# A change to a kernel

A Trainium2 kernel in raw Bass. Each change is traced through the code before it is run; then its result is given, and at the end why.

## The inputs

From the reference program:

~~~python
kernel_name = 'mk_adaln_d1_jaxref_r8_c0910b'
_drawn_inputs = setup_inputs
def setup_inputs(seed: int=0):
    np.random.seed(seed)
    _w = jnp.asarray
    def _L0_attn_setup():
        import jax, jax.numpy as jnp
        import numpy as np
        NUM_HEADS = 16
        BASE = 10000.0
        def _rope(t, cos_t, sin_t):
            k_max = t.shape[-1] // 2
            tr = t.reshape(*t.shape[:-1], k_max, 2)
            x0, x1 = (tr[..., 0], tr[..., 1])
            out = jnp.stack([cos_t * x0 - sin_t * x1, sin_t * x0 + cos_t * x1], axis=-1)
            return out.reshape(t.shape)
        key = jax.random.key(seed)
        ks = jax.random.split(key, 5)
        b, n, c = (4, 512, 128)
        return {'x': jax.random.normal(ks[0], (b, n, c), jnp.float32), 'W_qk': jax.random.normal(ks[1], (2 * c, c), jnp.float32) * 0.02, 'b_qk': jax.random.normal(ks[2], (2 * c,), jnp.float32) * 0.02, 'lepe_w': jax.random.normal(ks[3], (c, 1, 3), jnp.float32) * 0.1, 'lepe_b': jax.random.normal(ks[4], (c,), jnp.float32) * 0.02}
    _L0_attn_in = _L0_attn_setup()
    def _L0_ffn_setup():
        import jax, jax.numpy as jnp
        import numpy as np
        B, N, DIM = (2, 256, 128)
        HEADS, DIM_HEAD, EXPERTS = (8, 64, 8)
        SCALE = DIM_HEAD ** (-0.5)
        key = jax.random.key(seed)
        ks = jax.random.split(key, 6)
        dim_inner = HEADS * DIM_HEAD
        return {'x': jax.random.normal(ks[0], (B, N, DIM), jnp.float32), 'w_q': jax.random.normal(ks[1], (DIM, dim_inner), jnp.float32) * 0.02, 'w_k': jax.random.normal(ks[2], (DIM, dim_inner), jnp.float32) * 0.02, 'w_gate': jax.random.normal(ks[3], (DIM, HEADS * EXPERTS), jnp.float32) * 0.02, 'value_experts': jax.random.normal(ks[4], (EXPERTS, HEADS, DIM, DIM_HEAD), jnp.float32) * 0.02, 'output_experts': jax.random.normal(ks[5], (EXPERTS, HEADS, DIM_HEAD, DIM), jnp.float32) * 0.02}
    _L0_ffn_in = _L0_ffn_setup()
    _L0_c = _w((lambda *s: np.random.randn(*s).astype(np.float32) * 0.05)(4, 128))
    _L0_wmod = _w((lambda *s: np.random.randn(*s).astype(np.float32) * 0.05)(128, 6 * 128) * 128 ** (-0.5))
    _d = {'L0_attn_x': _L0_attn_in['x'], 'L0_attn_W_qk': _L0_attn_in['W_qk'], 'L0_attn_b_qk': _L0_attn_in['b_qk'], 'L0_attn_lepe_w': _L0_attn_in['lepe_w'], 'L0_attn_lepe_b': _L0_attn_in['lepe_b'], 'L0_ffn_w_q': _L0_ffn_in['w_q'], 'L0_ffn_w_k': _L0_ffn_in['w_k'], 'L0_ffn_w_gate': _L0_ffn_in['w_gate'], 'L0_ffn_value_experts': _L0_ffn_in['value_experts'], 'L0_ffn_output_experts': _L0_ffn_in['output_experts'], 'L0_c': _L0_c, 'L0_wmod': _L0_wmod}
    _x0 = _d['L0_attn_x']
    _d['L0_attn_x'] = jax.random.normal(jax.random.fold_in(jax.random.key(seed), 1), (4, 1024, 128), dtype=_x0.dtype)
    del _x0
    return _d
def setup_inputs(seed=0):
    import zlib
    import numpy as np
    out = dict(_drawn_inputs(seed))
    spreads = {}
    factors = {'L0_attn_W_qk': 8.0,
     'L0_attn_b_qk': 24.395,
     'L0_attn_lepe_b': 8.0,
     'L0_ffn_w_q': 8.0,
     'L0_ffn_w_k': 8.0,
     'L0_ffn_w_gate': 8.0,
     'L0_ffn_value_experts': 8.0,
     'L0_ffn_output_experts': 8.0}
    for name, (base, spread) in spreads.items():
        noise = np.random.default_rng([zlib.crc32(name.encode()), seed]).standard_normal(out[name].shape)
        drawn = base * np.exp(spread * noise) if base else spread * noise
        out[name] = jnp.asarray(drawn.astype(out[name].dtype))
    for name, factor in factors.items():
        out[name] = (out[name] * factor).astype(out[name].dtype)
    return out
~~~

## The kernel

This version passes the check below. Parts that the changes do not touch are left out, as marked.

~~~python
from contextlib import ExitStack
import numpy as np
import concourse.bass as bass
from concourse import mybir
B, N, C = 4, 1024, 128
T = N // 128
LH = 16
LD = C // LH
H, K, E = 8, 64, 8
HP = H // 2
EC = E * K // 128
SCALE = float(K) ** -0.5
EPS = 1e-5
MASKED = -1e30
SATURATED = 17.0
MOD_SA, MOD_CA, MOD_GA, MOD_SB, MOD_CB, MOD_GB = range(6)
CONSTS = {"ident": C, "rot": C, "rot_t": C, "same_head": C, "head_of": LH, "rank": E, "expert_of": EC,
          "causal": 128, "causal_t": 128, "row_of": H * 128}
KEPT = 7
CONST_AT = {n: sum(list(CONSTS.values())[:i]) for i, n in enumerate(CONSTS)}
MAX_ORDER = [4, 0, 5, 1, 6, 2, 7, 3]
KEY_ORDER = [0, 4, 1, 5, 2, 6, 3, 7]
HEAD_ORDER = [(what, n) for what, ns in (
    ("max", (0, 1)), ("values", (0, 1)), ("score", (0,)), ("values", (2,)), ("score", (1,)),
    ("max", (2, 3)), ("score", (2,)), ("values", (3,)), ("score", (3,)),
    ("max", (4, 5)), ("values", (4,)), ("score", (4, 5)),
    ("max", (6, 7)), ("values", (5,)), ("score", (6, 7)), ("row", (0,)), ("values", (6, 7)),
) for n in ns]
PROJECTED = [2, 3, 5, 7, 8, 8, 8, 8, 8]
VALUES_MAX = [(t, e) for t in (5, 6) for e in (1, 3, 5, 7)]
P_AT = [128 * (T * j - j * (j - 1) // 2) for j in range(T + 1)]
SMALL_LOADS = 10
DVE_STEPS = 48
def adaln_block(nc, x, w_qk_t, b_q, b_k, lepe_w, lepe_b, w_q, w_k, w_gate, v_exp, o_exp, c_t, w_mod, consts, out):
    f32, bf16, u32, f32r = mybir.dt.float32, mybir.dt.bfloat16, mybir.dt.uint32, mybir.dt.float32r
    ALU, ACT, AX = mybir.AluOpType, mybir.ActivationFunctionType, mybir.AxisListType
    ctx = ExitStack()
    with ctx:
        def sb(name, shape, dt=f32):
            return ctx.enter_context(nc.sbuf_tensor(name, shape, dt))
        per_batch = {}
        def sem(name, per=0):
            made = ctx.enter_context(nc.semaphore(name))
            per_batch[id(made)] = per
            return made
        def own(h):
            return slice(K * (h % 2), K * (h % 2) + K)
        def other(h):
            return own(h + 1)
        def tiles(ap, w=C):
            return ap.rearrange("p (t c) -> p t c", c=w)
        small_loaded = sem("small_loaded")
# ... lines 53 to 64 left out
        hT_ready = sem("hT_ready", 1)
        h2T_ready = sem("h2T_ready", 1)
        hn_ps = sem("hn_ps", 1)
        hn_ready = sem("hn_ready", 1)
        q_ps = sem("q_ps", 1)
        k_ps = sem("k_ps", 1)
        qmin_ready = sem("qmin_ready", 1)
        kmin_ready = sem("kmin_ready", 1)
        qexp_ready = sem("qexp_ready", 1)
        kexp_ready = sem("kexp_ready", 1)
        qT_ready = sem("qT_ready", 1)
        k_ready = sem("k_ready", 1)
        conv_mid = sem("conv_mid", 1)
        conv_ready = sem("conv_ready", 1)
# ... lines 79 to 104 left out
        max_ready = sem("max_ready", T * H)
        maxrow_ps = sem("maxrow_ps", H)
        maxrow_ready = sem("maxrow_ready", H)
        maxrow_in = sem("maxrow_in", 16 * H)
# ... lines 109 to 134 left out
        def const(name, rows=128):
            at, tensor = CONST_AT[name], cst
            if at >= kept:
                at, tensor = at - kept, cst_once
            return tensor[0:rows, at:at + CONSTS[name]]
        ident = const("ident")
        wqk_sb = sb("wqk_sb", [C, 2 * C])
        bq_sb, bk_sb = sb("bq_sb", [C, 1]), sb("bk_sb", [1, C])
        bq1_sb = sb("bq1_sb", [C, 1])
        lw_sb, lb_sb = sb("lw_sb", [C, 3]), sb("lb_sb", [C, 1])
        wq_sb, wk_sb = sb("wq_sb", [C, H * K]), sb("wk_sb", [C, H * K])
        wg_sb = sb("wg_sb", [C, H * E])
        v_w = sb("v_w", [C, E, H * K])
        o_w = sb("o_w", [128, H * EC, C])
        cT_sb, sig_sb, silu_sb = sb("cT_sb", [C, B]), sb("sig_sb", [C, B]), sb("silu_sb", [C, B])
# ... lines 150 to 163 left out
        conv, ke, qe, qT, kn = (spare[:, i * N:(i + 1) * N] for i in range(3, 8))
# ... lines 165 to 171 left out
        hn = v_flat[:, 0:T * (C + 1)].rearrange("p (t c) -> p t c", c=C + 1)
# ... lines 173 to 181 left out
        def wmod_view(m):
            return wmod_sb[:, m * C:(m + 1) * C]
# ... lines 184 to 189 left out
        m8, mrow = sb("m8", [128, 2, T]), sb("mrow", [T, 2, 128], f32r)
        rden = sb("rden", [128, 2, 4])
        PS = ctx.enter_context(nc.psum_tensor("PS", [128, 8 * 512], f32))
        def bank(i, n=1):
            return PS[:, i * 512:(i + n) * 512]
        def max_slot(h, t):
            return bank(4 if h == 0 else 1, 2) if t >= 4 else bank(6 if h == 0 else 0)
        block = ctx.enter_context(nc.Block())
        class Counts:
            def __init__(self, eng, first=0):
                self.eng, self.held, self.start = eng, None, {}
                self.ahead = 0
                self.target = eng.alloc_register(f"{eng.engine.name}_target")
                for per in sorted({p for p in per_batch.values() if p}):
                    self.start[per] = eng.alloc_register(f"{eng.engine.name}_start_{per}")
                    eng.reg_mov(self.start[per], first * per)
# ... lines 206 to 213 left out
            def next_batch(self):
                self.held = None
                for per, register in self.start.items():
                    self.eng.reg_add(register, register, per)
# ... lines 218 to 252 left out
            def deviations():
                for k in range(2):
                    pool.wait_ge(var_ready, upto(var_ready, k + 1))
                    nc.gpsimd.tensor_tensor(rstd[:], ve[:], half_sb[:], ALU.pow).then_inc(rstd_ready, 1)
# ... lines 257 to 265 left out
            def keep_x1():
                pool.wait_ge(x1_ready, upto(x1_ready, 1))
                pool.sem_inc(wait_carried, 1)
                nc.gpsimd.tensor_copy(x1_sb[:], x1_next).then_inc(x1_kept, 1)
# ... lines 270 to 297 left out
        def _(act):
            act.wait_ge(small_loaded, 16 * SMALL_LOADS)
            nc.scalar.activation(sig_sb[:], cT_sb[:], ACT.Exp, scale=-1.0).then_inc(silu_exp_ready, 1)
            act.wait_ge(setup_ready, 1)
            upto = Counts(act)
            def modulated():
                act.wait_ge(xnT_ps, upto(xnT_ps, 1))
                act.wait_ge(mod_picked, upto(mod_picked, 1))
                nc.scalar.activation(hT[:, 1:N + 1], bank(0, 2), ACT.Identity,
                                                      scale=modb[:, MOD_CA:MOD_CA + 1],
                                                      bias=modb[:, MOD_SA:MOD_SA + 1]).then_inc(hT_ready, 1)
                act.wait_ge(hT_ready, upto(hT_ready, 1))
                nc.scalar.activation(conv[:], hT[:, 1:N + 1], ACT.Identity,
                                                      scale=lw_sb[:, 1:2], bias=lb_sb[:]).then_inc(conv_mid, 1)
            def exp_keys():
                act.wait_ge(kmin_ready, upto(kmin_ready, 1))
                nc.scalar.activation(ke, ke, ACT.Exp).then_inc(kexp_ready, 1)
            def exp_queries():
                act.wait_ge(qmin_ready, upto(qmin_ready, 1))
                nc.scalar.activation(qe, qe, ACT.Exp).then_inc(qexp_ready, 1)
            def modulated_2():
                act.wait_ge(xnT_ps, upto(xnT_ps, 2))
                nc.scalar.activation(h2T[:], bank(6, 2), ACT.Identity,
                                                       scale=modb[:, MOD_CB:MOD_CB + 1],
                                                       bias=modb[:, MOD_SB:MOD_SB + 1]).then_inc(h2T_ready, 1)
            def double(h):
                act.wait_ge(oT_ps, upto(oT_ps, h // 2 + 1))
                if h >= 4:
                    act.wait_ge(z_ready, upto(z_ready, EC * (h - 3)))
                src = bank(2, 2)[K * (h % 2):K * (h % 2 + 1)]
                nc.scalar.activation(oT[0:K, h % 4, :], src, ACT.Copy)
                nc.scalar.activation(oT[K:2 * K, h % 4, :], src, ACT.Copy).then_inc(oT_ready, 1)
            def batch(last):
                def upper_parts(h, step):
                    q, k = qk[own(h), 0, h // 2, :], qk[own(h), 1, h // 2, :]
                    if step == 0:
                        if h >= 3:
                            act.wait_ge(score_ps, upto(score_ps, T * (h - 2)))
                        nc.scalar.activation(q_hl[own(h), h % 3, :], q, ACT.Copy).then_inc(q_hi_ready, 1)
                    elif step == 1:
                        nc.scalar.activation(k_hh[own(h), h % 3, :], k, ACT.Copy).then_inc(k_hi_ready, 1)
                    else:
                        nc.scalar.activation(k_hh[other(h), h % 3, :], k, ACT.Copy).then_inc(k_hh_ready, 1)
                def projected(t):
                    act.wait_ge(proj_ps, upto(proj_ps, t + 1))
                    nc.scalar.activation(qk[:, t % 2, t // 2, :], bank(4 + 2 * (t % 2), 2),
                                         ACT.Copy).then_inc(proj_ready, 1)
                projected(0)
                projected(1)
                act.wait_ge(top_ready, upto(top_ready, 1))
                nc.scalar.activation(gate[:], top[:], ACT.Exp, scale=-1.0).then_inc(topexp_ready, 1)
                act.wait_ge(out_stored, upto(out_stored, 0))
                for t in range(T):
                    act.wait_ge(val_ps, upto(val_ps, E * t + 1))
                    nc.scalar.activation(v_sb[:, t, :, 0:K], tiles(bank(E * t % 4), K), ACT.Copy).then_inc(val_first, 1)
                    for n in range(*PROJECTED[t:t + 2]):
                        projected(n)
                    if t == 1:
                        act.wait_ge(proj_ready, upto(proj_ready, 2))
                    if t in (1, 2):
                        for step in range(3):
                            upper_parts(t - 1, step)
                act.wait_ge(proj_ready, upto(proj_ready, 2 * HP))
                act.wait_ge(x1_kept, upto(x1_kept, 1))
                for h in range(H):
                    if h >= 2:
                        act.wait_ge(av_ps, upto(av_ps, 2 * (h - 1)))
                    for n, j in enumerate(KEY_ORDER):
                        act.wait_ge(score_ps, upto(score_ps, T * h + n + 1))
                        src = bank(3, 2)[:, 128 * j:N] if j < 4 else bank(5)[:, 128 * (j - 4):512]
                        nc.scalar.activation(p_sb[:, h % 2, P_AT[j]:P_AT[j + 1]], src, ACT.Exp,
                                             scale=SCALE).then_inc(prob_ready, 1)
                        if n in (1, 3, 5) and h + 2 < H:
                            upper_parts(h + 2, n // 2)
                        if h == H - 1 and n == 1:
                            act.wait_ge(selT_ps, upto(selT_ps, 1))
                            nc.scalar.activation(selT[:], bank(0, 2)[0:H], ACT.Copy).then_inc(selT_ready, 1)
                for what in (double, 0), (double, 1), modulated, (double, 2), (double, 3), exp_keys, exp_queries, \
                        (double, 4), (double, 5), (double, 6), (double, 7), modulated_2:
                    if isinstance(what, tuple):
                        what[0](what[1])
                    elif not last:
                        upto.ahead = 1
                        what()
                        upto.ahead = 0
                act.wait_ge(z_used, upto(z_used, H * EC))
                act.wait_ge(gb_ready, upto(gb_ready, 1))
                nc.scalar.activation(yT, bank(0, 2), ACT.Copy, scale=gb_sb[:]).then_inc(yT_ready, 1)
                upto.next_batch()
            modulated()
            exp_keys()
            exp_queries()
            modulated_2()
            with act.Fori(0, B - 1):
                batch(False)
            batch(True)
        @block.vector
        def _(dve):
# ... lines 396 to 399 left out
            def link0(ins):
                steps[0] += 1
                ins.then_inc(dve_step, 1)
                dve.wait_ge(dve_step, steps[0])
# ... lines 404 to 413 left out
            dve.wait_ge(small_loaded, 16 * SMALL_LOADS)
            v.tensor_copy(ident_b[:], ident)
            v.tensor_copy(causal_b[:], const("causal"))
            v.tensor_copy(causal_tb[:], const("causal_t"))
            v.tensor_copy(row_of_b[:], const("row_of", H))
            v.tensor_scalar(bq1_sb[:], bq_sb[:], 1.0, None, ALU.add)
            dve.wait_ge(silu_exp_ready, 1)
            link0(v.tensor_scalar(sig_sb[:], sig_sb[:], 1.0, None, ALU.add))
            link0(v.reciprocal(sig_sb[:], sig_sb[:]))
            v.tensor_tensor(silu_sb[:], sig_sb[:], cT_sb[:], ALU.mult).then_inc(silu_ready, 1)
            dve.wait_ge(mod_ps_ready, 1)
            link0(v.tensor_copy(mod_sb[:].rearrange("p m b -> p (m b)"), bank(0)[:, 0:6 * B]))
            for m in (MOD_CA, MOD_CB):
# ... lines 427 to 441 left out
            def link(ins):
                links[0] += 1
                ins.then_inc(dve_step, 1)
                dve.wait_ge(dve_step, upto(dve_step, base + links[0] - upto.ahead * DVE_STEPS))
            def variances(src):
                for t in range(T):
                    last = v.bn_stats(stats[:, t, :], src[:, t, :])
                link(last)
                dve.sem_inc(wait_carried, 1)
                for t in range(T):
                    last = v.bn_aggr(mv[:, t, :], stats[:, t, :])
                link(last)
                v.tensor_scalar(ve[:], mv[:, :, 1], EPS, None, ALU.add).then_inc(var_ready, 1)
            def normalised(src, k):
                dve.wait_ge(rstd_ready, upto(rstd_ready, k + 1))
                for t in range(T):
                    v.tensor_scalar(xn[:, t, :], src[:, t, :], mv[:, t, 0:1], rstd[:, t:t + 1],
                                                     ALU.subtract, ALU.mult).then_inc(xn_ready, 1)
            def first_norm(nb):
                link(v.tensor_copy(modb[:], mod_sb[:, :, bass.ds(nb, 1)].rearrange("p m b -> p (m b)")))
                dve.sem_inc(mod_picked, 1)
                dve.wait_ge(x_loaded, upto(x_loaded, 16))
                variances(x_sb)
            def first_norm_2():
                normalised(x_sb, 0)
            def h_natural():
                dve.wait_ge(hn_ps, upto(hn_ps, 1))
                v.tensor_copy(hn[:, :, 0:C], tiles(bank(6, 2)))
                v.memset(hn[:, :, C:C + 1], 1.0).then_inc(hn_ready, 1)
            def keys_min():
                dve.wait_ge(k_ps, upto(k_ps, 1))
                v.tensor_scalar(ke, bank(6, 2), 0.0, None, ALU.min).then_inc(kmin_ready, 1)
            def queries_min():
                dve.wait_ge(q_ps, upto(q_ps, 1))
                v.tensor_scalar(qe, bank(6, 2), bq_sb[:], 0.0, ALU.add, ALU.min).then_inc(qmin_ready, 1)
            def keys():
                dve.wait_ge(kexp_ready, upto(kexp_ready, 1))
                v.scalar_tensor_tensor(kn, bank(6, 2), 1.0, ke, ALU.add, ALU.max).then_inc(k_ready, 1)
            def queries():
                dve.wait_ge(qexp_ready, upto(qexp_ready, 1))
                v.scalar_tensor_tensor(qT, bank(6, 2), bq1_sb[:], qe, ALU.add, ALU.max).then_inc(qT_ready, 1)
            def keys_values():
                dve.wait_ge(kv_ps, upto(kv_ps, 1))
                v.tensor_tensor(kv_sb[:], bank(6)[:, 0:C], const("same_head"), ALU.mult).then_inc(kv_ready, 1)
                link(v.tensor_copy(ksum[:], bank(6)[:, C:C + 1]))
                v.tensor_scalar(kvz[:, C:C + LH], const("head_of"), ksum[:], None, ALU.mult).then_inc(kmean_ready, 1)
            def rotated():
                dve.wait_ge(rkv_ps, upto(rkv_ps, 1))
                v.tensor_copy(rkv_sb[:], bank(7)[:, 0:C]).then_inc(rkv_ready, 1)
            def rotated_back():
                dve.wait_ge(rrkv_ps, upto(rrkv_ps, 1))
                v.tensor_copy(kvz[:, 0:C], bank(6)[:, 0:C]).then_inc(rrkv_ready, 1)
                dve.wait_ge(den_ps, upto(den_ps, 1))
                v.tensor_scalar(den[:], bank(7)[:, 0:T * LH], 1e-6, None, ALU.add).then_inc(den_ready, 1)
                dve.wait_ge(den_ready, upto(den_ready, 1))
                link(v.reciprocal(den[:], den[:]))
            def convolved():
                dve.wait_ge(conv_mid, upto(conv_mid, 1))
                link(v.scalar_tensor_tensor(conv[:], hT[:, 0:N], lw_sb[:, 0:1], conv[:], ALU.mult, ALU.add))
                v.scalar_tensor_tensor(conv[:], hT[:, 2:N + 2], lw_sb[:, 2:3], conv[:],
                                                          ALU.mult, ALU.add).then_inc(conv_ready, 1)
            def attended():
                dve.wait_ge(att_ps, upto(att_ps, 1))
                att_h = att[:].rearrange("p t (h d) -> p (t h) d", d=LD)
                v.tensor_tensor(att_h, tiles(bank(6, 2), LD), den[:].unsqueeze(2).broadcast_to([128, T * LH, LD]),
                                ALU.mult).then_inc(att_ready, 1)
            def residual():
                dve.wait_ge(conv_ps, upto(conv_ps, 1))
                link(v.tensor_tensor(att[:], att[:], tiles(bank(6, 2)), ALU.add))
            def residual_2(nb):
                link(v.tensor_tensor(att[:], att[:], ga_row[:, bass.ds(nb, 1), :].broadcast_to([128, T, C]), ALU.mult))
            def residual_3():
                v.tensor_tensor(x1_next[:], att[:], x_sb[:], ALU.add).then_inc(x1_ready, 1)
            def residual_stats():
                dve.wait_ge(x1_ready, upto(x1_ready, 1))
                variances(x1_next)
            def second_norm():
                normalised(x1_next, 1)
            def batch(b, last):
# ... lines 521 to 531 left out
                v.reciprocal(gate[:], gate[:]).then_inc(gate_ready, 1)
                def maxima(h, ns):
                    for n in ns:
                        t = MAX_ORDER[n]
                        dve.wait_ge(max_ps, upto(max_ps, T * h + n + 1))
                        v.tensor_reduce(m8[:, h % 2, t:t + 1], max_slot(h, t)[:, 0:128 * (t + 1)], AX.X, ALU.max).then_inc(max_ready, 1)
                def max_row(h):
                    dve.wait_ge(maxrow_ps, upto(maxrow_ps, h + 1))
                    if h >= 2:
                        dve.wait_ge(maxrow_in, upto(maxrow_in, 16 * (h - 1)))
                    v.tensor_scalar(mrow[:, h % 2, :], max_slot(h, 0)[0:T, 0:128], -1.0, None,
                                                         ALU.mult).then_inc(maxrow_ready, 1)
                def lower_queries(h):
                    dve.wait_ge(q_hi_ready, upto(q_hi_ready, h + 1))
                    v.tensor_tensor(q_hl[other(h), h % 3, :], qk[own(h), 0, h // 2, :],
                                    q_hl[own(h), h % 3, :].bitcast(f32), ALU.subtract).then_inc(q_lo_ready, 1)
                def upper_queries(h):
                    if h >= 2:
                        dve.wait_ge(score_ps, upto(score_ps, T * (h - 1)))
                    v.tensor_copy(q_hm[own(h), h % 2, :], q_hl[own(h), h % 3, :].bitcast(f32)).then_inc(q_hm_ready, 1)
                for t in range(T):
                    dve.wait_ge(val_first, upto(val_first, t + 1))
                    for e in range(1, E):
                        dve.wait_ge(val_ps, upto(val_ps, E * t + e + 1))
                        dve.sem_inc(wait_carried, 1)
                        pick = mask[:, t * H:(t + 1) * H, e:e + 1].bitcast(u32).broadcast_to([128, H, K])
                        v.copy_predicated(v_sb[:, t, :, 0:K], pick, tiles(bank((E * t + e) % 4), K)).then_inc(val_picked, 1)
                        if (t, e) in VALUES_MAX:
                            maxima(0, (VALUES_MAX.index((t, e)),))
                        if (t, e) == (T - 1, 4):
                            max_row(0)
                        dve.wait_ge(val_picked, upto(val_picked, (E - 1) * t + e))
                    if t == 3:
                        lower_queries(0)
                        upper_queries(0)
                    if t == 4:
                        lower_queries(1)
                v.memset(v_sb[:, :, :, K:K + 1], 1.0).then_inc(mask_ready, 1)
                def heads_out(h, half):
                    dve.wait_ge(av_ps, upto(av_ps, 2 * h + half + 1))
                    src = bank(6 + half)[:, 0:4 * (K + 1)].rearrange("p (t k) -> p t k", k=K + 1)
                    link(v.reciprocal(rden[:, half, :], src[:, :, K]))
                    g = gate[:].rearrange("p (t h) -> p t h", h=H)[:, 4 * half:4 * half + 4, h]
                    link(v.tensor_tensor(rden[:, half, :], rden[:, half, :], g, ALU.mult))
                    v.tensor_tensor(o_sb[:, 4 * half:4 * half + 4, h, :], src[:, :, 0:K],
                                                    rden[:, half, :].unsqueeze(2).broadcast_to([128, 4, K]), ALU.mult).then_inc(o_ready, 1)
                for h in range(H):
                    if h + 1 < H:
                        maxima(h + 1, range(4))
                        upper_queries(h + 1)
                        maxima(h + 1, (4, 5))
                    if h == H - 1:
                        v.tensor_copy(gb_sb[:], modb[:, MOD_GB:MOD_GB + 1]).then_inc(gb_ready, 1)
                        dve.wait_ge(gb_ready, upto(gb_ready, 1))
                        if not last:
                            upto.ahead = 1
                            first_norm(b + 1)
                            upto.ahead = 0
                    if h >= 1:
                        heads_out(h - 1, 0)
                    if h + 1 < H:
                        maxima(h + 1, (6, 7))
                        max_row(h + 1)
                    if h + 2 < H:
                        lower_queries(h + 2)
                    if h >= 1:
                        heads_out(h - 1, 1)
                if not last:
                    upto.ahead = 1
                    first_norm_2()
                    upto.ahead = 0
                heads_out(H - 1, 0)
                between = {5: [h_natural], 8: [keys_min], 10: [keys], 11: [queries_min], 13: [queries],
                           14: [convolved], 16: [keys_values], 18: [rotated], 20: [rotated_back], 22: [attended],
                           23: [residual], 24: [lambda: residual_2(b + 1)], 25: [residual_3], 26: [residual_stats],
                           27: [second_norm]}
                for n in range(H * EC):
                    h, c = divmod(n, EC)
                    if c == 0:
                        dve.wait_ge(oT_ready, upto(oT_ready, h + 1))
                        dve.wait_ge(selB_ps, upto(selB_ps, h + 1))
                    if n >= 4:
                        dve.wait_ge(z_used, upto(z_used, n - 3))
                    v.scalar_tensor_tensor(z[:, n % 4, :], bank(4, 2), const("expert_of")[:, c:c + 1], oT[:, h % 4, :],
                                           ALU.is_equal, ALU.mult).then_inc(z_ready, 1)
                    if n == 2:
                        heads_out(H - 1, 1)
# ... lines 619 to 624 left out
                dve.wait_ge(x1_kept, upto(x1_kept, 1))
                v.tensor_tensor(out_sb, x1_sb[:], tiles(bank(2, 2)), ALU.add).then_inc(out_ready, 1)
                if not last:
                    assert links[0] == DVE_STEPS, links[0]
                upto.next_batch()
            first_norm(0)
            first_norm_2()
            h_natural()
            keys_min()
            keys()
            queries_min()
            queries()
            keys_values()
            rotated()
            convolved()
            rotated_back()
            attended()
# ... lines 642 to 652 left out
        def _(pe):
# ... lines 654 to 662 left out
            upto = Counts(pe)
            def transpose_tiles(first, src, signal, width=128, waits=None):
                for t in range(T):
                    if waits:
                        waits(t)
                    last = nc.tensor.transpose(bank(first, 2)[0:width, t * 128:(t + 1) * 128], src(t), ident)
                last.then_inc(signal, 1)
            def x_turned():
                transpose_tiles(0, lambda t: xn[:, t, :], xnT_ps,
                                waits=lambda t: pe.wait_ge(xn_ready, upto(xn_ready, t + 1)))
            def h_turned():
                pe.wait_ge(hT_ready, upto(hT_ready, 1))
                transpose_tiles(6, lambda t: hT[:, 1 + t * 128:1 + (t + 1) * 128], hn_ps)
            def keys():
                pe.wait_ge(hn_ready, upto(hn_ready, 1))
                for i in range(2):
                    mm(bank(6 + i), ones_sb[:], bk_sb[:].unsqueeze(1).broadcast_to([1, 4, C]), start=True, stop=True)
                    for t in range(4):
                        n = 4 * i + t
                        last = mm(bank(6 + i)[:, t * C:(t + 1) * C], hT[:, 1 + n * 128:1 + (n + 1) * 128],
                                  wqk_sb[:, C:2 * C], start=False, stop=True, skip_group_check=True)
                last.then_inc(k_ps, 1)
            def queries():
                pe.wait_ge(k_ready, upto(k_ready, 1))
                for i in range(2):
                    last = mm(bank(6 + i), wqk_sb[:, 0:C], hT[:, 1 + i * 512:1 + (i + 1) * 512], start=True, stop=True)
                last.then_inc(q_ps, 1)
            def keys_values():
                pe.wait_ge(qT_ready, upto(qT_ready, 1))
                for t in range(T):
                    last = mm(bank(6)[:, 0:C + 1], kn[:, t * C:(t + 1) * C], hn[:, t, :], start=t == 0, stop=t == T - 1)
                last.then_inc(kv_ps, 1)
            def rotated():
                pe.wait_ge(kv_ready, upto(kv_ready, 1))
                mm(bank(7)[:, 0:C], const("rot_t"), kv_sb[:], start=True, stop=True).then_inc(rkv_ps, 1)
# ... lines 698 to 712 left out
            def conv_turned():
                pe.wait_ge(conv_ready, upto(conv_ready, 1))
                pe.wait_ge(att_ready, upto(att_ready, 1))
                transpose_tiles(6, lambda t: conv[:, t * 128:(t + 1) * 128], conv_ps)
            def x1_turned():
                transpose_tiles(6, lambda t: xn[:, t, :], xnT_ps,
                                waits=lambda t: pe.wait_ge(xn_ready, upto(xn_ready, T + t + 1)))
            def projection(t):
                if t >= 2:
                    pe.wait_ge(proj_ready, upto(proj_ready, t - 1))
                w = (wq_sb, wk_sb)[t % 2][:, t // 2 * 128:(t // 2 + 1) * 128]
                for i in range(2):
                    last = mm(bank(4 + 2 * (t % 2) + i), w, h2T[:, i * 512:(i + 1) * 512], start=True, stop=True)
                last.then_inc(proj_ps, 1)
            def batch(last_batch):
                def max_tile(h, n):
                    t = MAX_ORDER[n]
                    if n >= 2:
                        pe.wait_ge(max_ready, upto(max_ready, T * h + n - 1))
                    elif h:
                        pe.wait_ge(max_ready, upto(max_ready, T * h))
                        pe.wait_ge(maxrow_ready, upto(maxrow_ready, h))
                    dst = max_slot(h, t)
                    if n == 0:
                        pe.wait_ge(q_lo_ready, upto(q_lo_ready, h + 1))
                        pe.wait_ge(k_hh_ready, upto(k_hh_ready, h + 1))
                    q = q_hl[:, h % 3, t * 128:(t + 1) * 128]
                    w = 128 * (t + 1)
                    for at in range(0, w, 512):
                        to = min(at + 512, w)
                        mm(dst[:, at:to], q, k_hh[:, h % 3, at:to], start=True, stop=True)
                    mm(dst[:, w - 128:w], ident_b[:], causal_b[:], start=False, stop=True,
                                       skip_group_check=True).then_inc(max_ps, 1)
                def max_row(h):
                    pe.wait_ge(max_ready, upto(max_ready, T * (h + 1)))
                    nc.tensor.transpose(max_slot(h, 0)[0:T, 0:128], m8[:, h % 2, :], ident).then_inc(maxrow_ps, 1)
                def score_tile(h, n):
                    j = KEY_ORDER[n]
                    if n >= 2:
                        pe.wait_ge(prob_ready, upto(prob_ready, T * h + n - 1))
                    else:
                        if h:
                            pe.wait_ge(prob_ready, upto(prob_ready, T * h))
                        pe.wait_ge(maxrow_in, upto(maxrow_in, 16 * (h + 1)))
                    dst, off = (bank(3, 2), 0) if j < 4 else (bank(5), 512)
                    if n == 0:
                        pe.wait_ge(q_hm_ready, upto(q_hm_ready, h + 1))
                        pe.wait_ge(k_lo_ready, upto(k_lo_ready, h + 1))
                    edge = max(512, 128 * (j + 1)) if j < 4 else N
                    spans = [(at, to) for at, to in ((128 * j, edge), (edge, N)) if at < to]
                    for k, q, start in ((k_hh[:, h % 3], q_hl[:, h % 3], True), (k_l1[:, h % 2], q_hm[:, h % 2], False)):
                        for at, to in spans:
                            last = mm(dst[:, at - off:to - off], k[:, j * 128:(j + 1) * 128], q[:, at:to], start=start,
                                      stop=True, skip_group_check=not start)
                    at = 128 * j
                    return mm(dst[:, at - off:at - off + 128], ident_b[:], causal_tb[:], start=False, stop=True,
                              skip_group_check=True)
                def av_tile(h, i):
                    need = 1 + max(KEY_ORDER.index(j) for j in range(i + 1))
                    pe.wait_ge(prob_ready, upto(prob_ready, T * h + need))
                    half = i // 4
                    if i % 4 == 0 and h:
                        pe.wait_ge(o_ready, upto(o_ready, 2 * (h - 1) + half + 1))
                    for j in range(i + 1):
                        at = P_AT[j] + 128 * (i - j)
                        last = mm(bank(6 + half)[:, (i % 4) * (K + 1):(i % 4 + 1) * (K + 1)],
                                  p_sb[:, h % 2, at:at + 128], v_sb[:, j, h, :], start=j == 0, stop=j == i)
                    if i % 4 == 3:
                        last.then_inc(av_ps, 1)
# ... lines 782 to 786 left out
                for t in range(T):
                    for e in range(E):
# ... lines 789 to 796 left out
                                pe.wait_ge(val_first, upto(val_first, t4 + 1))
                        mm(bank(n % 4), h2T[:, t * 128:(t + 1) * 128], v_w[:, e, :],
                                          start=True, stop=True).then_inc(val_ps, 1)
                        if e == 1:
                            for n in range(*PROJECTED[t:t + 2]):
                                projection(n)
                        if (t, e) == VALUES_MAX[0]:
                            pe.wait_ge(proj_ready, upto(proj_ready, 2 * HP))
                        if (t, e) in VALUES_MAX:
                            max_tile(0, VALUES_MAX.index((t, e)))
                        if (t, e) == (T - 1, 3):
                            max_row(0)
                pe.wait_ge(val_picked, upto(val_picked, T * (E - 1)))
                pe.wait_ge(val_first, upto(val_first, T))
                pe.wait_ge(maxrow_ready, upto(maxrow_ready, 1))
                for h in range(H):
                    if h == 1:
                        pe.wait_ge(val_ready, upto(val_ready, T))
                        pe.wait_ge(mask_ready, upto(mask_ready, 1))
                    if h == H - 1:
                        pe.wait_ge(max_ready, upto(max_ready, T * H))
                        pe.wait_ge(maxrow_ready, upto(maxrow_ready, H))
                        transpose_tiles(0, lambda t: sel[:, t * H:(t + 1) * H], selT_ps, width=H)
                    for what, n in HEAD_ORDER:
                        if what == "max" and h + 1 < H:
                            max_tile(h + 1, n)
                        if what == "row" and h + 1 < H:
                            max_row(h + 1)
                        if what == "score" and h < H:
                            score_tile(h, n).then_inc(score_ps, 1)
                        if what == "values" and h >= 1:
                            av_tile(h - 1, n)
                def turn_pair(h):
                    if h:
                        pe.wait_ge(oT_ready, upto(oT_ready, h))
                    pe.wait_ge(o_ready, upto(o_ready, 2 * (h + 2)))
                    transpose_tiles(2, lambda t: o_sb[:, t, h:h + 2, :].rearrange("p h k -> p (h k)"), oT_ps)
                def spread_experts(h):
                    if h:
                        pe.wait_ge(z_ready, upto(z_ready, EC * h))
                    for i in range(2):
                        last = mm(bank(4 + i), row_of_b[:, h * 128:(h + 1) * 128], selT[:, i * 512:(i + 1) * 512],
                                  start=True, stop=True)
                    last.then_inc(selB_ps, 1)
# ... lines 841 to 846 left out
                if not last_batch:
                    upto.ahead = 1
                    x_turned()
                    upto.ahead = 0
                for n in range(4, T):
                    av_tile(H - 1, n)
                between = {1: h_turned, 4: keys, 7: queries, 11: keys_values, 13: rotated,
                           15: rotated_back, 18: attended, 20: conv_turned, 27: x1_turned}
                for n in range(H * EC):
                    h, c = divmod(n, EC)
                    pe.wait_ge(z_ready, upto(z_ready, n + 1))
                    if not last_batch and n == 0:
                        upto.ahead = 1
                        pe.wait_ge(hT_ready, upto(hT_ready, 1))
# ... lines 861 to 863 left out
                                  start=n == 0, stop=n == H * EC - 1)
                    last.then_inc(z_used, 1)
                    if c == 2 and h % 2 == 0 and h + 2 < H:
                        turn_pair(h + 2)
                    if c == 0 and h + 1 < H:
                        spread_experts(h + 1)
                    if n == 1:
                        pe.wait_ge(o_ready, upto(o_ready, 2 * H))
                    if not last_batch and n in between:
                        upto.ahead = 1
                        between[n]()
                        upto.ahead = 0
                if not last_batch:
# ... lines 877 to 916 left out
def kernel(L0_attn_x, L0_attn_W_qk, L0_attn_b_qk, L0_attn_lepe_w, L0_attn_lepe_b, L0_ffn_w_q, L0_ffn_w_k,
# ... lines 918 to 934 left out
    aps = {n: nc.dram_tensor(n, a.shape, mybir.dt.from_np(a.dtype), kind="ExternalInput").ap()
           for n, a in arrays.items()}
    out = nc.dram_tensor("out", (B, N, C), mybir.dt.float32, kind="ExternalOutput").ap()
# ... lines 938 to 940 left out
~~~

## The check

Each version is built for the chip and then run in the instruction-level simulator with its race detector on. The run must end, and the outputs must be finite and agree with the reference within bounds. A version can fail by a data race, a semaphore race, a deadlock, NaN or inf, wrong values, a read of memory that it has not written, or a refusal by the build. The simulator fills memory that was never written with NaN and refuses most reads of bytes that still belong to an earlier tile. The race detector takes semaphore waits and drains, with what follows from them, as order. Queue order serves between TensorE's matmuls and transposes, except in the row-tile case below; on another engine it does not order a compute instruction's write after an earlier compute instruction's read, whatever the distance. It also counts as data races, when nothing orders them, two engines on one PSUM bank and 32-partition quadrant, reads included; two matmuls from different row tiles of one tiling mode into one bank and quadrant; and two Pool instructions in which different Q7 cores both read or both write the same 16 partitions, the cores being counted from each operand's start partition. A wait on an engine's compute instruction covers its earlier compute instructions. Most reads of SBUF or PSUM bytes last written under another tensor's name are refused, padding included.

## Change 1, to the kernel above

~~~diff
--- before.py
+++ after.py
@@ -27,7 +27,10 @@
     ("max", (6, 7)), ("values", (5,)), ("score", (6, 7)), ("row", (0,)), ("values", (6, 7)),
 ) for n in ns]
 PROJECTED = [2, 3, 5, 7, 8, 8, 8, 8, 8]
-VALUES_MAX = [(t, e) for t in (5, 6) for e in (1, 3, 5, 7)]
+VALUES_MAX = {(t, e): (h, n) for h, at in enumerate(
+    (((4, 0), (4, 2), (4, 4), (4, 6), (5, 0), (5, 2), (5, 4), (5, 6)),
+     ((6, 1), (6, 3), (6, 5), (6, 7), (7, 1), (7, 2), (7, 4), (7, 5)))) for n, (t, e) in enumerate(at)}
+VALUES_ROW = {(6, 0): 0, (7, 7): 1}
 P_AT = [128 * (T * j - j * (j - 1) // 2) for j in range(T + 1)]
 SMALL_LOADS = 10
 DVE_STEPS = 48
@@ -68,8 +71,8 @@
         hn_ready = sem("hn_ready", 1)
         q_ps = sem("q_ps", 1)
         k_ps = sem("k_ps", 1)
-        qmin_ready = sem("qmin_ready", 1)
-        kmin_ready = sem("kmin_ready", 1)
+        qneg_ready = sem("qneg_ready", 1)
+        kneg_ready = sem("kneg_ready", 1)
         qexp_ready = sem("qexp_ready", 1)
         kexp_ready = sem("kexp_ready", 1)
         qT_ready = sem("qT_ready", 1)
@@ -140,7 +143,7 @@
         ident = const("ident")
         wqk_sb = sb("wqk_sb", [C, 2 * C])
         bq_sb, bk_sb = sb("bq_sb", [C, 1]), sb("bk_sb", [1, C])
-        bq1_sb = sb("bq1_sb", [C, 1])
+        bq1_sb, bqm_sb = sb("bq1_sb", [C, 1]), sb("bqm_sb", [C, 1])
         lw_sb, lb_sb = sb("lw_sb", [C, 3]), sb("lb_sb", [C, 1])
         wq_sb, wk_sb = sb("wq_sb", [C, H * K]), sb("wk_sb", [C, H * K])
         wg_sb = sb("wg_sb", [C, H * E])
@@ -193,7 +196,7 @@
         def bank(i, n=1):
             return PS[:, i * 512:(i + n) * 512]
         def max_slot(h, t):
-            return bank(4 if h == 0 else 1, 2) if t >= 4 else bank(6 if h == 0 else 0)
+            return bank(4 if h < 2 else 1, 2) if t >= 4 else bank(6 if h < 2 else 0)
         block = ctx.enter_context(nc.Block())
         class Counts:
             def __init__(self, eng, first=0):
@@ -309,12 +312,19 @@
                 act.wait_ge(hT_ready, upto(hT_ready, 1))
                 nc.scalar.activation(conv[:], hT[:, 1:N + 1], ACT.Identity,
                                                       scale=lw_sb[:, 1:2], bias=lb_sb[:]).then_inc(conv_mid, 1)
+            def h_natural():
+                act.wait_ge(hn_ps, upto(hn_ps, 1))
+                nc.scalar.activation(hn[:, :, 0:C], tiles(bank(6, 2)), ACT.Copy).then_inc(hn_ready, 1)
             def exp_keys():
-                act.wait_ge(kmin_ready, upto(kmin_ready, 1))
-                nc.scalar.activation(ke, ke, ACT.Exp).then_inc(kexp_ready, 1)
+                act.wait_ge(k_ps, upto(k_ps, 1))
+                nc.scalar.activation(ke, bank(6, 2), ACT.Relu, scale=-1.0).then_inc(kneg_ready, 1)
+                act.wait_ge(kneg_ready, upto(kneg_ready, 1))
+                nc.scalar.activation(ke, ke, ACT.Exp, scale=-1.0).then_inc(kexp_ready, 1)
             def exp_queries():
-                act.wait_ge(qmin_ready, upto(qmin_ready, 1))
-                nc.scalar.activation(qe, qe, ACT.Exp).then_inc(qexp_ready, 1)
+                act.wait_ge(q_ps, upto(q_ps, 1))
+                nc.scalar.activation(qe, bank(6, 2), ACT.Relu, scale=-1.0, bias=bqm_sb[:]).then_inc(qneg_ready, 1)
+                act.wait_ge(qneg_ready, upto(qneg_ready, 1))
+                nc.scalar.activation(qe, qe, ACT.Exp, scale=-1.0).then_inc(qexp_ready, 1)
             def modulated_2():
                 act.wait_ge(xnT_ps, upto(xnT_ps, 2))
                 nc.scalar.activation(h2T[:], bank(6, 2), ACT.Identity,
@@ -372,8 +382,8 @@
                         if h == H - 1 and n == 1:
                             act.wait_ge(selT_ps, upto(selT_ps, 1))
                             nc.scalar.activation(selT[:], bank(0, 2)[0:H], ACT.Copy).then_inc(selT_ready, 1)
-                for what in (double, 0), (double, 1), modulated, (double, 2), (double, 3), exp_keys, exp_queries, \
-                        (double, 4), (double, 5), (double, 6), (double, 7), modulated_2:
+                for what in (double, 0), (double, 1), modulated, h_natural, exp_keys, (double, 2), (double, 3), \
+                        exp_queries, (double, 4), (double, 5), (double, 6), (double, 7), modulated_2:
                     if isinstance(what, tuple):
                         what[0](what[1])
                     elif not last:
@@ -385,6 +395,7 @@
                 nc.scalar.activation(yT, bank(0, 2), ACT.Copy, scale=gb_sb[:]).then_inc(yT_ready, 1)
                 upto.next_batch()
             modulated()
+            h_natural()
             exp_keys()
             exp_queries()
             modulated_2()
@@ -417,6 +428,7 @@
             v.tensor_copy(causal_tb[:], const("causal_t"))
             v.tensor_copy(row_of_b[:], const("row_of", H))
             v.tensor_scalar(bq1_sb[:], bq_sb[:], 1.0, None, ALU.add)
+            v.tensor_scalar(bqm_sb[:], bq_sb[:], -1.0, None, ALU.mult)
             dve.wait_ge(silu_exp_ready, 1)
             link0(v.tensor_scalar(sig_sb[:], sig_sb[:], 1.0, None, ALU.add))
             link0(v.reciprocal(sig_sb[:], sig_sb[:]))
@@ -464,16 +476,8 @@
                 variances(x_sb)
             def first_norm_2():
                 normalised(x_sb, 0)
-            def h_natural():
-                dve.wait_ge(hn_ps, upto(hn_ps, 1))
-                v.tensor_copy(hn[:, :, 0:C], tiles(bank(6, 2)))
-                v.memset(hn[:, :, C:C + 1], 1.0).then_inc(hn_ready, 1)
-            def keys_min():
-                dve.wait_ge(k_ps, upto(k_ps, 1))
-                v.tensor_scalar(ke, bank(6, 2), 0.0, None, ALU.min).then_inc(kmin_ready, 1)
-            def queries_min():
-                dve.wait_ge(q_ps, upto(q_ps, 1))
-                v.tensor_scalar(qe, bank(6, 2), bq_sb[:], 0.0, ALU.add, ALU.min).then_inc(qmin_ready, 1)
+            def h_ones():
+                v.memset(hn[:, :, C:C + 1], 1.0)
             def keys():
                 dve.wait_ge(kexp_ready, upto(kexp_ready, 1))
                 v.scalar_tensor_tensor(kn, bank(6, 2), 1.0, ke, ALU.add, ALU.max).then_inc(k_ready, 1)
@@ -551,20 +555,24 @@
                     v.tensor_copy(q_hm[own(h), h % 2, :], q_hl[own(h), h % 3, :].bitcast(f32)).then_inc(q_hm_ready, 1)
                 for t in range(T):
                     dve.wait_ge(val_first, upto(val_first, t + 1))
+                    if (t, 0) in VALUES_MAX:
+                        maxima(VALUES_MAX[t, 0][0], (VALUES_MAX[t, 0][1],))
+                    if (t, 0) in VALUES_ROW:
+                        max_row(VALUES_ROW[t, 0])
                     for e in range(1, E):
                         dve.wait_ge(val_ps, upto(val_ps, E * t + e + 1))
                         dve.sem_inc(wait_carried, 1)
                         pick = mask[:, t * H:(t + 1) * H, e:e + 1].bitcast(u32).broadcast_to([128, H, K])
                         v.copy_predicated(v_sb[:, t, :, 0:K], pick, tiles(bank((E * t + e) % 4), K)).then_inc(val_picked, 1)
                         if (t, e) in VALUES_MAX:
-                            maxima(0, (VALUES_MAX.index((t, e)),))
-                        if (t, e) == (T - 1, 4):
-                            max_row(0)
+                            maxima(VALUES_MAX[t, e][0], (VALUES_MAX[t, e][1],))
                         dve.wait_ge(val_picked, upto(val_picked, (E - 1) * t + e))
-                    if t == 3:
+                        if (t, e) in VALUES_ROW:
+                            max_row(VALUES_ROW[t, e])
+                    if t == 2:
                         lower_queries(0)
                         upper_queries(0)
-                    if t == 4:
+                    if t == 3:
                         lower_queries(1)
                 v.memset(v_sb[:, :, :, K:K + 1], 1.0).then_inc(mask_ready, 1)
                 def heads_out(h, half):
@@ -576,9 +584,11 @@
                     v.tensor_tensor(o_sb[:, 4 * half:4 * half + 4, h, :], src[:, :, 0:K],
                                                     rden[:, half, :].unsqueeze(2).broadcast_to([128, 4, K]), ALU.mult).then_inc(o_ready, 1)
                 for h in range(H):
+                    if 2 <= h + 1 < H:
+                        maxima(h + 1, range(4))
                     if h + 1 < H:
-                        maxima(h + 1, range(4))
                         upper_queries(h + 1)
+                    if 2 <= h + 1 < H:
                         maxima(h + 1, (4, 5))
                     if h == H - 1:
                         v.tensor_copy(gb_sb[:], modb[:, MOD_GB:MOD_GB + 1]).then_inc(gb_ready, 1)
@@ -589,7 +599,7 @@
                             upto.ahead = 0
                     if h >= 1:
                         heads_out(h - 1, 0)
-                    if h + 1 < H:
+                    if 2 <= h + 1 < H:
                         maxima(h + 1, (6, 7))
                         max_row(h + 1)
                     if h + 2 < H:
@@ -601,10 +611,9 @@
                     first_norm_2()
                     upto.ahead = 0
                 heads_out(H - 1, 0)
-                between = {5: [h_natural], 8: [keys_min], 10: [keys], 11: [queries_min], 13: [queries],
-                           14: [convolved], 16: [keys_values], 18: [rotated], 20: [rotated_back], 22: [attended],
-                           23: [residual], 24: [lambda: residual_2(b + 1)], 25: [residual_3], 26: [residual_stats],
-                           27: [second_norm]}
+                between = {3: [h_ones], 6: [keys], 10: [queries], 11: [convolved], 13: [keys_values], 15: [rotated],
+                           17: [rotated_back], 19: [attended], 21: [residual], 22: [lambda: residual_2(b + 1)],
+                           23: [residual_3], 25: [residual_stats], 27: [second_norm]}
                 for n in range(H * EC):
                     h, c = divmod(n, EC)
                     if c == 0:
@@ -629,10 +638,8 @@
                 upto.next_batch()
             first_norm(0)
             first_norm_2()
-            h_natural()
-            keys_min()
+            h_ones()
             keys()
-            queries_min()
             queries()
             keys_values()
             rotated()
@@ -800,27 +807,28 @@
                         if e == 1:
                             for n in range(*PROJECTED[t:t + 2]):
                                 projection(n)
-                        if (t, e) == VALUES_MAX[0]:
+                        if VALUES_MAX.get((t, e)) == (0, 0):
                             pe.wait_ge(proj_ready, upto(proj_ready, 2 * HP))
                         if (t, e) in VALUES_MAX:
-                            max_tile(0, VALUES_MAX.index((t, e)))
-                        if (t, e) == (T - 1, 3):
-                            max_row(0)
+                            max_tile(*VALUES_MAX[t, e])
+                        if (t, e) in VALUES_ROW:
+                            max_row(VALUES_ROW[t, e])
                 pe.wait_ge(val_picked, upto(val_picked, T * (E - 1)))
                 pe.wait_ge(val_first, upto(val_first, T))
-                pe.wait_ge(maxrow_ready, upto(maxrow_ready, 1))
+                pe.wait_ge(max_ready, upto(max_ready, 2 * T))
                 for h in range(H):
                     if h == 1:
                         pe.wait_ge(val_ready, upto(val_ready, T))
                         pe.wait_ge(mask_ready, upto(mask_ready, 1))
+                        pe.wait_ge(maxrow_ready, upto(maxrow_ready, 2))
                     if h == H - 1:
                         pe.wait_ge(max_ready, upto(max_ready, T * H))
                         pe.wait_ge(maxrow_ready, upto(maxrow_ready, H))
                         transpose_tiles(0, lambda t: sel[:, t * H:(t + 1) * H], selT_ps, width=H)
                     for what, n in HEAD_ORDER:
-                        if what == "max" and h + 1 < H:
+                        if what == "max" and 2 <= h + 1 < H:
                             max_tile(h + 1, n)
-                        if what == "row" and h + 1 < H:
+                        if what == "row" and 2 <= h + 1 < H:
                             max_row(h + 1)
                         if what == "score" and h < H:
                             score_tile(h, n).then_inc(score_ps, 1)
@@ -850,8 +858,8 @@
                     upto.ahead = 0
                 for n in range(4, T):
                     av_tile(H - 1, n)
-                between = {1: h_turned, 4: keys, 7: queries, 11: keys_values, 13: rotated,
-                           15: rotated_back, 18: attended, 20: conv_turned, 27: x1_turned}
+                between = {0: h_turned, 2: keys, 5: queries, 9: keys_values, 11: rotated,
+                           13: rotated_back, 16: attended, 18: conv_turned, 26: x1_turned}
                 for n in range(H * EC):
                     h, c = divmod(n, EC)
                     pe.wait_ge(z_ready, upto(z_ready, n + 1))
@@ -867,7 +875,7 @@
                         turn_pair(h + 2)
                     if c == 0 and h + 1 < H:
                         spread_experts(h + 1)
-                    if n == 1:
+                    if n == 0:
                         pe.wait_ge(o_ready, upto(o_ready, 2 * H))
                     if not last_batch and n in between:
                         upto.ahead = 1
~~~

### Trace

**Step 1: hunks in order.**
- `VALUES_MAX` becomes a dict for heads 0 and 1; `VALUES_ROW` is new.
- `qmin_ready`/`kmin_ready` become `qneg_ready`/`kneg_ready`; `bqm_sb` [C,1] is added.
- `max_slot`: head 1 moves from banks 0 to 2 onto banks 4, 5 and 6.
- ACT: `h_natural` is added; `exp_keys`/`exp_queries` run Relu from banks 6 and 7, then Exp; the doubles are reordered.
- DVE: `bqm_sb` is written; `h_ones` replaces `h_natural`; the two min functions go; head 1's maxima and row move into the values loop, head 0's move earlier in it; `lower_queries` moves one tile earlier; `between` moves earlier.
- PE: the same moves, new waits on `max_ready` 16 and `maxrow_ready` 2, and the `o_ready` wait at n=0.

**Step 2: names and arithmetic.** `exp(-relu(-k))` equals `exp(min(k,0))`. With `bias=bqm_sb`, which is -bq, the query form is `exp(min(q+bq,0))`. `bqm_sb` is written in DVE setup. ACT reads it after `q_ps`, PE sent that after `k_ready`, and DVE sent that after setup. ACT may read PSUM and take a [128,1] bias. The Trainium skill's page "ScalarE: Activation LUTs" gives func(scale·in + bias).

**Step 3: Relu to Exp on ACT.** Relu writes `ke` and increments `kneg_ready`; Exp waits on it, so the in-place read is ordered. DVE `keys` waits `kexp_ready` before it reads banks 6 and 7, so the two readers do not collide. PE `queries` waits `k_ready`. The query side has the same chain through `qT_ready`. The removed functions contained no `link`, so the 48-step count is unchanged.

**Step 4: is the ones column safe?** `hn` lies in `v_flat`, which head 7's `av_tile` reads. `h_ones` is at n=3, after `heads_out(H - 1, 1)` at n=2, which waits `av_ps` 16. The last value reads are done. No semaphore sits on the memset, but PE `keys_values` waits `qT_ready`, a later DVE increment that covers it. ACT writes columns 0:C and the memset column C, so their bytes are disjoint. ACT's write waits `hn_ps`, sent behind every `av_tile`; the tensor engine page says matmuls complete in program order. Closed. The spare-region allocation and DVE's dispatch of `between` are left out.

**Step 5: bank 7 at n=0.** `h_turned` writes banks 6 and 7 while `heads_out(7, 1)` may read bank 7. PE now waits `o_ready` 16 at n=0, before `between[0]`. DVE reaches that increment after z 2, and z 0 to 3 need no `z_used`. `spread_experts(1)` at n=0 waits `z_ready` 4, which z 3 supplies. No cycle here.

**Step 6: ACT order against `turn_pair`.** ACT runs doubles 0 and 1, modulated, h_natural (`hn_ps`, PE 0), exp_keys (`k_ps`, PE 2), then doubles 2 and 3. PE 2 runs `turn_pair(2)` on `oT_ready` 2, already met, then `keys` on `hn_ready`. DVE z 4 needs `oT_ready` 2, `selB_ps` 2 and `z_used` 1. DVE 6 `keys` gets `kexp_ready`. PE 4 waits `z_ready` 8; z 7 needs `z_used` 4. PE 5 `queries` finds `k_ready`; exp_queries follows doubles 2 and 3, whose `oT_ps` 2 came at PE 2. DVE 8 needs `oT_ready` 3, also met. DVE 10 `queries` can run before PE 8's demand for `z_ready` 12.

**Step 7: the middle of the chain.** PE 9 `keys_values` needs DVE 10; z 10 needs `z_used` 7. DVE 13 needs PE 9; z 13 needs `z_used` 10, incremented before PE 9's extra work. PE 11 `rotated` needs DVE 13. DVE 15 needs PE 11 and `z_used` 12. PE 12 wants `z_ready` 16, given by z 15. PE 13 needs DVE 15's `rkv_ready`.

**Step 8: PE 16 against DVE 17.** At PE 16, `spread_experts(5)` first waits `z_ready` 20, so z 19 must issue. DVE 17 `rotated_back` waits `rrkv_ps` and `den_ps`. Would `den_ps` come only from PE `attended` at 16? Then DVE would stop at 17 and PE would wait for z 19 for ever. PE's `rotated_back` and `attended` bodies are left out, so this remains undecided. The printed `kmean_ready`, separate from `rrkv_ready`, lets the denominator start before `kvz[:, 0:C]` is copied, which is compatible with the matmul sitting in PE `rotated_back` at 13. No printed line shows the cycle.

**Step 9: the tail.** DVE 19 `attended` follows z 19, so PE 16 has `z_ready` 20 and can send `att_ps`. PE 18 runs `turn_pair(6)` on `oT_ready` 6 (doubles 4 and 5, `oT_ps` 3 from PE 10, `z_ready` 8), then conv_turned on DVE 19. DVE 21 needs PE 18 and `z_used` 18. PE 20 wants z 23, past residual at 21. PE 24 wants z 27, issued before second_norm. PE 26 waits for DVE 27, whose z needs only `z_used` 24. Closed.

**Step 10: maxima in the values loop.** PE (4,0) waits `proj_ready` 8; ACT gives the eighth in t=3, so projections have left banks 4 to 7. `q_lo_ready` 1 comes from DVE at the end of t=2 and needs `q_hi_ready` 1 from ACT t=1. `lower_queries(1)` at t=3 needs ACT t=2. No cycle. Head 0: n=2 at (4,4) waits `max_ready` 1; n=7 at (5,6) waits 6, given at (5,2). The row at (6,0) waits 8, given by DVE at (5,6). DVE's row comes right after `val_first` 7.

Head 1: n=0 at (6,1) waits `max_ready` 8, `maxrow_ready` 1 and `q_lo_ready` 2, so DVE has left bank 6. n=7 at (7,5) waits 14, given at (7,2). The row at (7,7) waits 16, given at (7,5). DVE reads it after `val_picked` 56. `m8` and `mrow` use slot 1, while slot 0 is rewritten for head 2 only after `maxrow_ps` 1.

**Step 11: handover to the heads.** Scores write banks 3 to 5 after `max_ready` 16 and the value waits. Bank 6 still holds row 1 for DVE; `av_tile(0, 0)` comes at h=1, after the new `maxrow_ready` 2 wait. `max_tile(2, 0)` writes banks 1 and 2 after the value waits. Totals stay 64 maxima and 8 rows on both engines, since h+1 runs 2 to 7. `upper_queries(1)` still runs at h=0, before head 1's score needs `q_hm_ready` 2.

**Step 12: forecast.** No printed line gives a fault. The riskiest new access is `h_ones` into `v_flat`, closed by `heads_out(H - 1, 1)` waiting `av_ps` 16 and by `qT_ready`. The remaining risk is a deadlock at PE 16 and DVE 17, should the hidden denominator matmul sit in `attended`. A pass is the forecast.

Verdict before the run: it passes the check (chance of passing: 82 in 100).

### Result

The version failed with a semaphore race.

~~~text
SemaphoreRace: SP (I-90) increments semaphore 156:maxrow_in from 16 to 32 and is not ordered after PE (I-3814)'s wait for it >= 16, which can be met by SP (I-87) (incremented it to 16) and also by this update: on hardware the wait may pass after either.
~~~

## Trying a fix

The message concerns `maxrow_in`. PE (I-3814) waits for 16, head 0's row, in `score_tile(0, n)`; SP (I-90) is the next row's update, from 16 to 32, and SP (I-87) the counted one. Before the change, `("row", (0,))` sent head 1's transpose behind `score_tile(0, 0)`, so row 1 followed that wait. The `VALUES_ROW` entry `(7, 7): 1` now sends it before the head loop. DVE's `max_row(1)` then increments `maxrow_ready` to 2, likely SP's cue, with nothing waiting for row 0, because its `maxrow_in` wait starts at `h >= 2`. The two DMAs have no order between them. A repair that keeps this one semaphore and PE's wait for 16 must order row 1's DMA after PE's wait or after row 0's landing. A DVE wait for 16 before `maxrow_ready` 2 gives the latter and keeps the early maxima. Later rows still follow their PE waits.

~~~diff
--- before.py
+++ after.py
@@ -542,6 +542,6 @@
                 def max_row(h):
                     dve.wait_ge(maxrow_ps, upto(maxrow_ps, h + 1))
-                    if h >= 2:
-                        dve.wait_ge(maxrow_in, upto(maxrow_in, 16 * (h - 1)))
+                    if h >= 1:
+                        dve.wait_ge(maxrow_in, upto(maxrow_in, 16 * max(h - 1, 1)))
                     v.tensor_scalar(mrow[:, h % 2, :], max_slot(h, 0)[0:T, 0:128], -1.0, None,
                                                          ALU.mult).then_inc(maxrow_ready, 1)
~~~

DVE's `max_row(1)` now waits for `maxrow_in` 16, so `maxrow_ready` 2 and the DMA behind it follow all of row 0's increments; PE's wait is then safe. Waits for `h >= 2` keep their counts, and `DVE_STEPS` is untouched. Row 0 is signalled at tile 6, so no cycle shows, unless the unprinted SP code first waits for something DVE sends later. A second fault hidden by the first, around the PE 16 and DVE 17 order, remains the main risk. Chance of passing: 77 in 100.

The patched version passed the check.

The run confirms that one DVE wait removes the race and that neither a deadlock nor a second fault appears; the patched version was not run on a chip. The patch cures the fault: row 1's signal now follows row 0's landing. It gives up any overlap of those two transfers, and the `mask_ready` memset behind `max_row(1)` waits too. That SP starts a row on `maxrow_ready` remains a guess at left-out lines, marked likely.

## Why change 1 failed

The rule comes from the message and the detector's treatment of a wait for at least a count: a later increment is safe when it is ordered after that wait, or after the increments that the wait counted. Before the change the first held, through `maxrow_ps` 2 and `maxrow_ready` 2 behind PE's wait. The patch supplies the second.

On a chip, the Trainium skill's page "DMA: Bandwidth & Descriptors" says two DMAs in flight on one semaphore can fill each other's count, so scores could read an incomplete row. Whether SP lets both be in flight is left out, so harm is possible but not settled; not run.

The trace in hindsight. Steps 10 and 11 fell short. Step 10 followed "The row at (7,7) waits 16, given at (7,5)" through `max_ready`, `m8` and `mrow`, and stopped at DVE. Step 11 then put scores after `max_ready` 16 without visiting their own wait on `maxrow_in`. The move was assumed safe once bank and slot reuse closed.

The printed code gave the warning: `maxrow_in = sem("maxrow_in", 16 * H)` is one semaphore for all rows. Asking which PE wait preceded `max_row(1)` before and after the move would have pointed to the race, though the SP lines that decide it are left out.

Step 8's open deadlock did not occur in the patched version, which keeps those lines. Step 12 forecast a pass, which was false, and named `h_ones` as the riskiest access; the risk was the moved row.

To carry over. When a producer step is moved ahead of a consumer's wait, follow its signals through to the DMA semaphore, and check that the next transfer's increment still comes after the wait for the previous count, or after the increments which that wait counted.
